# A change to a kernel

A Trainium2 kernel in Tile for eight cores. Each change is traced through the code before it is run; then its result is given, and at the end why.

## The kernel

This version passes the check below.

~~~python
import numpy as np
import concourse.bass as bass
from concourse import mybir
BF = mybir.dt.bfloat16
F32 = mybir.dt.float32
ALU = mybir.AluOpType
ACTF = mybir.ActivationFunctionType
AX = mybir.AxisListType
CORES = ("core_a", "core_b", "hbm")
GROUP = [list(range(8))]
def input_shard_spec():
    return {
        "L0_attn_x": (CORES, None, None),
        "L0_c": (CORES, None),
        "L0_ffn_first_linear": (CORES, None, None),
        "L0_ffn_second_linear": (CORES, None, None),
    }
def kernel(tc, ins, outs):
    nc = tc.nc
    out = outs[0]
    sb = tc.alloc_tile_pool(name="sb", bufs=1)
    wk = tc.alloc_tile_pool(name="wk", bufs=3)
    ps = tc.alloc_tile_pool(name="ps", bufs=1, space=bass.MemoryType.PSUM)
    def bank(tag, bufs, dt=F32, n=512):
        return ps.tile([128, n], dt, tag=tag, bufs=bufs, name=tag)
    x_sb = sb.tile([128, 4, 256], BF, name="x_sb")
    nc.sync.dma_start(out=x_sb[:], in_=ins["L0_attn_x"][0].rearrange("(c p) d -> p c d", p=128))
    rows = sb.tile([4, 256], BF, name="rows")
    for i, k in enumerate(["L0_c", "L0_attn_bq", "L0_attn_bk", "L0_attn_bv"]):
        src = ins[k][0:1, :] if k == "L0_c" else ins[k][:].unsqueeze(0)
        nc.scalar.dma_start(out=rows[i:i + 1, :], in_=src)
    bo_row = sb.tile([1, 256], BF, name="bo_row")
    nc.scalar.dma_start(out=bo_row[:], in_=ins["L0_attn_bo"][:].unsqueeze(0))
    wmod = sb.tile([128, 2, 1536], BF, name="wmod")
    wsrc = ins["L0_wmod"][:, :].rearrange("(k p) f -> p k f", p=128)
    nc.sync.dma_start(out=wmod[:, :, 0:512], in_=wsrc[:, :, 0:512])
    wn = {}
    for k in ["Wq", "Wk", "Wv", "Wo"]:
        t = sb.tile([128, 2, 256], BF, name=k + "_n")
        nc.scalar.dma_start(out=t[:], in_=ins["L0_attn_" + k][:, :].rearrange("(k p) f -> p k f", p=128))
        wn[k] = t
    w1n = sb.tile([128, 4, 256], BF, name="w1n")
    nc.sync.dma_start(out=w1n[:], in_=ins["L0_ffn_first_linear"][0].rearrange("(k p) f -> p k f", p=128))
    w2n = sb.tile([128, 2, 512], BF, name="w2n")
    nc.scalar.dma_start(out=w2n[:], in_=ins["L0_ffn_second_linear"][0].rearrange("(k p) f -> p k f", p=128))
    nc.sync.dma_start(out=wmod[:, :, 512:1536], in_=wsrc[:, :, 512:1536])
    emb = sb.tile([8, 256], BF, name="emb")
    nc.scalar.dma_start(out=emb[:], in_=ins["L0_ffn_expert_embeddings"][:, :])
    lt = nc.inline_tensor(np.tril(np.ones((8, 8), np.float32), -1), name="lt_table")
    ltm = sb.tile([1, 8], F32, name="ltm")
    pid = nc.sync.partition_id()
    nc.sync.dma_start(out=ltm[:], in_=lt[bass.ds(pid, 1), :])
    ident = sb.tile([128, 128], BF, name="ident")
    tri = sb.tile([128, 128], BF, name="tri")
    allones = sb.tile([128, 128], BF, name="allones")
    identf = sb.tile([128, 128], F32, name="identf")
    nc.gpsimd.memset(allones[:], 1.0)
    nc.gpsimd.affine_select(out=tri[:], in_=allones[:], compare_op=ALU.is_ge, fill=0.0, base=0,
                            pattern=[[1, 128]], channel_multiplier=-1)
    nc.gpsimd.affine_select(out=ident[:], in_=allones[:], compare_op=ALU.is_equal, fill=0.0, base=0,
                            pattern=[[1, 128]], channel_multiplier=-1)
    nc.vector.tensor_copy(identf[:], ident[:])
    par_np = np.zeros((128, 2), np.float32)
    p = np.arange(128)
    par_np[:, 0] = ((p // 16) % 2 == 0)
    par_np[:, 1] = ((p // 16) % 2 == 1)
    par_d = nc.inline_tensor(par_np, name="par_table")
    parm = sb.tile([128, 2], F32, name="parm")
    nc.gpsimd.dma_start(out=parm[:], in_=par_d[:, :])
    bd_np = np.zeros((128, 2, 8, 17), np.float32)
    for h in range(8):
        bd_np[16 * h:16 * h + 16, :, h, :] = 1.0
    bd_d = nc.inline_tensor(bd_np.reshape(128, 272), name="bd_table")
    bdm = sb.tile([128, 272], F32, name="bdm")
    nc.gpsimd.dma_start(out=bdm[:], in_=bd_d[:, :])
    wt_mine = sb.tile([128, 2, 1024], BF, name="wt_mine")
    wt_all = sb.tile([128, 8, 2048], BF, name="wt_all")
    cnt_all = sb.tile([1, 8, 8], F32, name="cnt_all")
    y_all = sb.tile([128, 8, 1024], BF, name="y_all")
    wT = {}
    for a, b in (("Wq", "Wk"), ("Wv", "Wo")):
        pt = bank("T", 2, BF, 1024)
        for n, k in enumerate((a, b)):
            for oc in range(2):
                for ic in range(2):
                    o = n * 512 + ic * 256 + oc * 128
                    nc.tensor.transpose(pt[:, o:o + 128], wn[k][:, oc, ic * 128:(ic + 1) * 128], ident[:])
        t = sb.tile([128, 2, 2, 256], BF, name=a + "T")
        nc.vector.tensor_copy(t[:].rearrange("p a b c -> p (a b c)"), pt[:])
        wT[a] = t[:, 0]
        wT[b] = t[:, 1]
    pc = bank("Y", 2)
    for k in range(2):
        nc.tensor.matmul(pc[:, 4 * k:4 * k + 4], lhsT=rows[:, k * 128:(k + 1) * 128], rhs=ident[0:4, 0:4], start=True, stop=True)
    cols = sb.tile([128, 2, 4], F32, name="cols")
    nc.vector.tensor_copy(cols[:].rearrange("p a b -> p (a b)"), pc[:, 0:8])
    bv_c = sb.tile([128, 2], BF, name="bv_c")
    nc.vector.tensor_copy(bv_c[:], cols[:, :, 3])
    sg = sb.tile([128, 2], F32, name="sg")
    nc.scalar.activation(sg[:], cols[:, :, 0], ACTF.Tanh, scale=0.5)
    nc.vector.tensor_scalar(sg[:], sg[:], 0.5, 0.5, ALU.mult, ALU.add)
    sc = sb.tile([128, 2], BF, name="sc")
    nc.vector.tensor_tensor(sc[:], sg[:], cols[:, :, 0], ALU.mult)
    scb = sb.tile([128, 2, 128], BF, name="scb")
    nc.vector.tensor_copy(scb[:], sc[:].unsqueeze(2).to_broadcast([128, 2, 128]))
    def mod_cols(i, pt, off):
        for m in range(2):
            for k in range(2):
                nc.tensor.matmul(pt[:, off + m:off + m + 1], lhsT=wmod[:, k, i * 256 + m * 128:i * 256 + (m + 1) * 128],
                                 rhs=sc[:, k:k + 1], start=(k == 0), stop=(k == 1))
    mods = sb.tile([128, 8], F32, name="mods")
    pm = bank("Y", 2)
    mod_cols(0, pm, 0)
    mod_cols(1, pm, 2)
    nc.vector.tensor_copy(mods[:, 0:2], pm[:, 0:2])
    nc.vector.tensor_scalar(mods[:, 2:4], pm[:, 2:4], 1.0, None, ALU.add)
    eps = 1e-5
    def ln_stats(src_ap, tag):
        st = wk.tile([128, 4, 6], F32, name=tag + "st")
        mv = wk.tile([128, 4, 2], F32, name=tag + "mv")
        return st, mv
    st1 = sb.tile([128, 4, 6], F32, name="st1")
    mv1 = sb.tile([128, 4, 2], F32, name="mv1")
    rs1 = sb.tile([128, 4], F32, name="rs1")
    xh = sb.tile([128, 4, 256], BF, name="xh")
    for c in range(4):
        nc.vector.bn_stats(st1[:, c], x_sb[:, c])
        nc.vector.bn_aggr(mv1[:, c], st1[:, c])
    nhalf = sb.tile([128, 4], F32, name="nhalf")
    nc.gpsimd.memset(nhalf[:], -0.5)
    nc.gpsimd.tensor_scalar(rs1[:], mv1[:, :, 1], eps, None, ALU.add)
    nc.gpsimd.tensor_tensor(rs1[:], rs1[:], nhalf[:], ALU.pow)
    hT = sb.tile([128, 2, 512], BF, name="hT")
    pth = bank("T", 2, BF, 1024)
    for c in range(4):
        nc.vector.tensor_scalar(xh[:, c], x_sb[:, c], mv1[:, c, 0:1], rs1[:, c:c + 1], ALU.subtract, ALU.mult)
        for k in range(2):
            nc.tensor.transpose(pth[:, k * 512 + c * 128:k * 512 + (c + 1) * 128], xh[:, c, k * 128:(k + 1) * 128], ident[:])
    for k in range(2):
        nc.vector.tensor_scalar(hT[:, k], pth[:, k * 512:(k + 1) * 512], mods[:, 2 + k:3 + k], mods[:, k:k + 1], ALU.mult, ALU.add)
    qT = sb.tile([128, 2, 512], BF, name="qT")
    qX = sb.tile([128, 2, 2, 512], BF, name="qX")
    kT = sb.tile([128, 2, 512], BF, name="kT")
    for which, dst, bi in (("Wk", kT, 2), ("Wq", qT, 1)):
        for m in range(2):
            pt = bank("A", 4)
            for k in range(2):
                nc.tensor.matmul(pt[:], lhsT=wT[which][:, k, m * 128:(m + 1) * 128], rhs=hT[:, k], start=(k == 0), stop=(k == 1))
            zr = wk.tile([128, 512], BF, name="zr")
            zm = wk.tile([128, 512], F32, name="zm")
            nc.scalar.activation(zr[:], pt[:], ACTF.Relu, bias=cols[:, m, bi:bi + 1])
            nc.vector.tensor_scalar(zm[:], pt[:], cols[:, m, bi:bi + 1], 0.0, ALU.add, ALU.min)
            nc.scalar.activation(zm[:], zm[:], ACTF.Exp)
            nc.vector.tensor_tensor(dst[:, m], zm[:], zr[:], ALU.add)
            if which == "Wq":
                for par in range(2):
                    nc.vector.tensor_scalar(qX[:, m, par], dst[:, m], parm[:, par:par + 1], None, ALU.mult)
    vA = sb.tile([128, 4, 16, 17], BF, name="vA")
    nc.gpsimd.memset(vA[:], 1.0)
    for c2 in range(2):
        pt = bank("A", 4)
        for cc_ in range(2):
            c = c2 * 2 + cc_
            for k in range(2):
                nc.tensor.matmul(pt[:, cc_ * 256:(cc_ + 1) * 256], lhsT=hT[:, k, c * 128:(c + 1) * 128], rhs=wT["Wv"][:, k],
                                 start=(k == 0), stop=(k == 1))
        nc.vector.tensor_copy(vA[:, c2 * 2:c2 * 2 + 2, :, 0:16], pt[:].rearrange("p (c h d) -> p c h d", c=2, h=16))
    kt = sb.tile([128, 3, 256], BF, name="kt")
    pk = bank("T", 2, BF, 1024)
    for c in range(3):
        for m in range(2):
            nc.tensor.transpose(pk[:, c * 256 + m * 128:c * 256 + (m + 1) * 128], kT[:, m, c * 128:(c + 1) * 128], ident[:])
    nc.vector.tensor_copy(kt[:].rearrange("p a b -> p (a b)"), pk[:, 0:768])
    Sb = sb.tile([128, 3, 272], BF, name="Sb")
    pS = bank("Y", 2)
    for c in range(3):
        for m in range(2):
            nc.tensor.matmul(pS[:, m * 136:(m + 1) * 136], lhsT=kt[:, c, m * 128:(m + 1) * 128],
                             rhs=vA[:, c, m * 8:(m + 1) * 8, :].rearrange("p h d -> p (h d)"),
                             start=(c == 0 and m == 0), stop=True, skip_group_check=True)
        nc.vector.tensor_tensor(Sb[:, c], pS[:, 0:272], bdm[:], ALU.mult)
    sT = sb.tile([128, 2, 8, 512], BF, name="sT")
    for c2 in range(2):
        for j in range(8):
            m, r = j // 4, 32 * (j % 4)
            pt = bank("A", 4)
            for ci in range(2):
                c = c2 * 2 + ci
                nc.tensor.matmul(pt[:, ci * 256:(ci + 1) * 256], lhsT=kT[r:r + 32, m, c * 128:(c + 1) * 128],
                                 rhs=qX[r:r + 32, m, :, c * 128:(c + 1) * 128], start=True, stop=True,
                                 tile_position=(r, 0))
            nc.vector.tensor_tensor(sT[:, c2, j].rearrange("p (b q) -> p b q", b=4), pt[:].rearrange("p (b q) -> p b q", b=4),
                                    tri[:].unsqueeze(1).to_broadcast([128, 4, 128]), ALU.mult)
    def gate(i, name):
        pt = bank("Y", 2)
        for k in range(2):
            nc.tensor.matmul(pt[:, 0:256], lhsT=scb[:, k], rhs=wmod[:, k, i * 256:(i + 1) * 256], start=(k == 0), stop=(k == 1))
        g = sb.tile([128, 256], F32, name=name)
        sgn = wk.tile([128, 256], F32, name="sgn")
        nc.vector.tensor_scalar(sgn[:], pt[:, 0:256], 0.0, 2.0, ALU.is_ge, ALU.mult)
        raw = wk.tile([128, 256], F32, name="raw")
        nc.vector.tensor_copy(raw[:], pt[:, 0:256])
        nc.vector.scalar_tensor_tensor(g[:], raw[:], -1.0, raw[:], ALU.mult, ALU.max)
        nc.vector.tensor_scalar(g[:], g[:], 0.25, None, ALU.max)
        nc.vector.scalar_tensor_tensor(g[:], sgn[:], -1.0, g[:], ALU.add, ALU.mult)
        return g
    ga = gate(2, "ga")
    gb = gate(5, "gb")
    WoG = sb.tile([128, 2, 256], BF, name="WoG")
    nc.vector.tensor_tensor(WoG[:], wT["Wo"], ga[:].unsqueeze(1).to_broadcast([128, 2, 256]), ALU.mult)
    pb = bank("Y", 2)
    for k in range(2):
        nc.tensor.matmul(pb[0:1, 0:256], lhsT=bv_c[:, k:k + 1], rhs=wT["Wo"][:, k], start=(k == 0), stop=False)
    nc.tensor.matmul(pb[0:1, 0:256], lhsT=allones[0:1, 0:1], rhs=bo_row[:], start=False, stop=True)
    boG = sb.tile([1, 256], BF, name="boG")
    nc.vector.tensor_tensor(boG[:], pb[0:1, 0:256], ga[0:1, :], ALU.mult)
    pm2 = bank("Y", 2)
    mod_cols(3, pm2, 0)
    mod_cols(4, pm2, 2)
    nc.vector.tensor_copy(mods[:, 4:6], pm2[:, 0:2])
    nc.vector.tensor_scalar(mods[:, 6:8], pm2[:, 2:4], 1.0, None, ALU.add)
    for half in range(2):
        pt = bank("T", 2, BF, 1024)
        for a in range(4):
            for b in range(2):
                if half == 0:
                    o, src = b * 512 + a * 128, w1n[:, a, b * 128:(b + 1) * 128]
                else:
                    o, src = a * 256 + b * 128, w2n[:, b, a * 128:(a + 1) * 128]
                nc.tensor.transpose(pt[:, o:o + 128], src, ident[:])
        nc.scalar.copy(wt_mine[:, half], pt[:])
    with tc.collective(replica_groups=GROUP, shared_outs=[wt_all[:]], sems=1) as cc:
        inc = cc.remote_dma_broadcast_einops(wt_all[:], wt_mine[:].rearrange("p a b -> p (a b)"), remote_sem=cc.sems[0],
                                             repeat="R p f -> S p R f")
        cc.wait_inc(cc.sems[0], inc, acquire=[wt_all[:]])
    x1 = sb.tile([128, 4, 256], F32, name="x1")
    st2 = sb.tile([128, 4, 6], F32, name="st2")
    mv2 = sb.tile([128, 4, 2], F32, name="mv2")
    rs2 = sb.tile([128, 4], F32, name="rs2")
    h2T = sb.tile([128, 2, 512], BF, name="h2T")
    h2F = sb.tile([128, 2, 512], F32, name="h2F")
    for c in range(4):
        pn = bank("Y", 2)
        first = True
        if c > 0:
            for m in range(2):
                nc.tensor.matmul(pn[:, m * 136:(m + 1) * 136], lhsT=qT[:, m, c * 128:(c + 1) * 128],
                                 rhs=Sb[:, c - 1, m * 136:(m + 1) * 136], start=first, stop=False, skip_group_check=True)
                first = False
        for hh in range(16):
            j, par = hh // 2, hh % 2
            o = ((c % 2) * 2 + par) * 128
            nc.tensor.matmul(pn[:, hh * 17:(hh + 1) * 17], lhsT=sT[:, c // 2, j, o:o + 128], rhs=vA[:, c, hh, :],
                             start=first, stop=(hh == 15), skip_group_check=True)
            first = False
        nd = pn[:, 0:272].rearrange("p (h d) -> p h d", d=17)
        rd = wk.tile([128, 16], F32, name="rd")
        nc.vector.reciprocal(rd[:], nd[:, :, 16])
        o_sb = wk.tile([128, 16, 16], BF, name="o_sb")
        nc.vector.tensor_tensor(o_sb[:], nd[:, :, 0:16], rd[:].unsqueeze(2).to_broadcast([128, 16, 16]), ALU.mult)
        po = bank("T", 2, BF, 1024)
        of = o_sb[:].rearrange("p h d -> p (h d)")
        for k in range(2):
            nc.tensor.transpose(po[:, k * 128:(k + 1) * 128], of[:, k * 128:(k + 1) * 128], ident[:])
        oT = wk.tile([128, 256], BF, name="oT")
        nc.scalar.copy(oT[:], po[:, 0:256])
        pw = bank("A", 4)
        for k in range(2):
            nc.tensor.matmul(pw[:, 0:256], lhsT=oT[:, k * 128:(k + 1) * 128], rhs=WoG[:, k], start=(k == 0), stop=False)
        nc.tensor.matmul(pw[:, 0:256], lhsT=allones[0:1, :], rhs=boG[:], start=False, stop=True)
        nc.vector.tensor_tensor(x1[:, c], pw[:, 0:256], x_sb[:, c], ALU.add)
        nc.vector.bn_stats(st2[:, c], x1[:, c])
        nc.vector.bn_aggr(mv2[:, c], st2[:, c])
        nc.gpsimd.tensor_scalar(rs2[:, c:c + 1], mv2[:, c, 1:2], eps, None, ALU.add)
        nc.gpsimd.tensor_tensor(rs2[:, c:c + 1], rs2[:, c:c + 1], nhalf[:, 0:1], ALU.pow)
        xf = wk.tile([128, 256], F32, name="xf")
        nc.vector.tensor_scalar(xf[:], x1[:, c], mv2[:, c, 0:1], rs2[:, c:c + 1], ALU.subtract, ALU.mult)
        pf = bank("A", 4)
        for k in range(2):
            nc.tensor.transpose(pf[:, k * 128:(k + 1) * 128], xf[:, k * 128:(k + 1) * 128], identf[:])
            nc.scalar.activation(h2F[:, k, c * 128:(c + 1) * 128], pf[:, k * 128:(k + 1) * 128], ACTF.Identity,
                                 scale=mods[:, 6 + k:7 + k], bias=mods[:, 4 + k:5 + k])
        nc.gpsimd.tensor_copy(h2T[:, :, c * 128:(c + 1) * 128], h2F[:, :, c * 128:(c + 1) * 128])
    pe_ = bank("Y", 2)
    for k in range(2):
        nc.tensor.matmul(pe_[:, 8 * k:8 * k + 8], lhsT=emb[:, k * 128:(k + 1) * 128], rhs=ident[0:8, 0:8], start=True, stop=True)
    embT = sb.tile([128, 2, 8], F32, name="embT")
    nc.vector.tensor_copy(embT[:].rearrange("p a b -> p (a b)"), pe_[:, 0:16])
    pl = bank("Y", 2)
    for c in range(4):
        for k in range(2):
            nc.tensor.matmul(pl[:, c * 8:(c + 1) * 8], lhsT=h2F[:, k, c * 128:(c + 1) * 128], rhs=embT[:, k], start=(k == 0), stop=(k == 1))
    dt_ = sb.tile([128, 4, 8], F32, name="dots")
    nc.vector.tensor_copy(dt_[:].rearrange("p a b -> p (a b)"), pl[:, 0:32])
    m8 = sb.tile([128, 4, 8], F32, name="m8")
    for c in range(4):
        nc.vector.max(m8[:, c], dt_[:, c])
    ex = sb.tile([128, 4, 8], F32, name="ex")
    mk = sb.tile([128, 4, 8], F32, name="mk")
    nc.vector.tensor_tensor(ex[:], dt_[:], m8[:, :, 0:1].to_broadcast([128, 4, 8]), ALU.subtract)
    nc.vector.tensor_tensor(mk[:], dt_[:], m8[:, :, 1:2].to_broadcast([128, 4, 8]), ALU.is_ge)
    nc.scalar.activation(ex[:], ex[:], ACTF.Exp)
    nc.vector.tensor_tensor(ex[:], ex[:], mk[:], ALU.mult)
    es = sb.tile([128, 4], F32, name="es")
    nc.vector.tensor_reduce(es[:], ex[:], AX.X, ALU.add)
    nc.vector.reciprocal(es[:], es[:])
    wts = sb.tile([128, 4, 8], F32, name="wts")
    nc.vector.tensor_tensor(wts[:], ex[:], es[:].unsqueeze(2).to_broadcast([128, 4, 8]), ALU.mult)
    on = sb.tile([128, 4, 8], BF, name="on")
    nc.vector.tensor_scalar(on[:], wts[:], 0.0, None, ALU.is_gt)
    pq = bank("Y", 2)
    for c in range(4):
        nc.tensor.matmul(pq[0:1, 64:72], lhsT=allones[:, 0:1], rhs=on[:, c], start=(c == 0), stop=(c == 3))
    cnt = sb.tile([1, 8], F32, name="cnt")
    nc.vector.tensor_copy(cnt[:], pq[0:1, 64:72])
    with tc.collective(replica_groups=GROUP, shared_outs=[cnt_all[:]], sems=1) as cc:
        inc = cc.remote_dma_broadcast_einops(cnt_all[:], cnt[:], remote_sem=cc.sems[0], repeat="R p f -> S p R f")
        cc.wait_inc(cc.sems[0], inc, acquire=[cnt_all[:]])
    cm = sb.tile([1, 8, 8], F32, name="cm")
    nc.vector.tensor_tensor(cm[:], cnt_all[:].rearrange("p r e -> p e r"), ltm[:].unsqueeze(1).to_broadcast([1, 8, 8]), ALU.mult)
    base = sb.tile([1, 8], F32, name="base")
    nc.vector.tensor_reduce(base[:], cm[:], AX.X, ALU.add)
    onesf = sb.tile([1, 128], F32, name="onesf")
    nc.vector.memset(onesf[:], 1.0)
    pcu = bank("Y", 2)
    nc.tensor.matmul(pcu[:, 0:32], lhsT=tri[:], rhs=on[:].rearrange("p a b -> p (a b)"), start=True, stop=False, skip_group_check=True)
    for c in range(3):
        for d in range(c + 1, 4):
            nc.tensor.matmul(pcu[:, d * 8:(d + 1) * 8], lhsT=allones[:], rhs=on[:, c], start=False, stop=False, skip_group_check=True)
    for c in range(4):
        nc.tensor.matmul(pcu[:, c * 8:(c + 1) * 8], lhsT=onesf[:], rhs=base[:], start=False, stop=(c == 3), skip_group_check=True)
    wkp = sb.tile([128, 4, 8], BF, name="wkp")
    nc.vector.scalar_tensor_tensor(wkp[:].rearrange("p a b -> p (a b)"), pcu[:, 0:32], 512.0, wts[:].rearrange("p a b -> p (a b)"),
                                   ALU.is_le, ALU.mult)
    py = [bank("Y", 2) for _ in range(2)]
    for e in range(8):
        pwb = bank("T", 2)
        for c in range(4):
            nc.tensor.matmul(pwb[:, c * 128:(c + 1) * 128], lhsT=wkp[:, c, e:e + 1].to_broadcast([128, 128]), rhs=ident[:], start=True, stop=True)
        hs = wk.tile([128, 2, 512], BF, name="hs")
        for k in range(2):
            nc.vector.tensor_tensor(hs[:, k], pwb[:], h2T[:, k], ALU.mult)
        it = wk.tile([128, 4, 512], BF, name="it")
        w1T = wt_all[:, e, 0:1024].rearrange("p (k i) -> p k i", k=2)
        w2T = wt_all[:, e, 1024:2048].rearrange("p (k h) -> p k h", k=4)
        for i in range(4):
            pi = bank("A", 4)
            for k in range(2):
                nc.tensor.matmul(pi[:], lhsT=w1T[:, k, i * 128:(i + 1) * 128], rhs=hs[:, k], start=(k == 0), stop=(k == 1))
            if i % 2 == 0 or (e + i) % 4 == 1:
                nc.scalar.activation(it[:, i], pi[:], ACTF.Relu)
            else:
                nc.vector.tensor_scalar(it[:, i], pi[:], 0.0, None, ALU.max)
        for c in range(4):
            for i in range(4):
                nc.tensor.matmul(py[c // 2][:, (c % 2) * 256:(c % 2 + 1) * 256], lhsT=it[:, i, c * 128:(c + 1) * 128], rhs=w2T[:, i],
                                 start=(e == 0 and i == 0 and c % 2 == 0), stop=(e == 7 and i == 3), skip_group_check=True)
    yo = sb.tile([128, 4, 256], BF, name="yo")
    for c in range(4):
        tt = wk.tile([128, 256], F32, name="tt")
        nc.vector.tensor_tensor(tt[:], py[c // 2][:, (c % 2) * 256:(c % 2 + 1) * 256], gb[:], ALU.mult)
        nc.vector.tensor_tensor(yo[:, c], tt[:], x1[:, c], ALU.add)
    with tc.collective(replica_groups=GROUP, shared_outs=[y_all[:]], sems=1) as cc:
        inc = cc.remote_dma_broadcast_einops(y_all[:], yo[:].rearrange("p a b -> p (a b)"), remote_sem=cc.sems[0], repeat="R p f -> S p R f")
        cc.wait_inc(cc.sems[0], inc, acquire=[y_all[:]])
    for i, eng in enumerate([nc.sync, nc.scalar]):
        for r in range(i * 4, i * 4 + 4):
            eng.dma_start(out=out[r].rearrange("(c p) d -> p c d", p=128), in_=y_all[:, r].rearrange("p (c d) -> p c d", c=4))
    ps.release()
    wk.release()
    sb.release()
~~~

## The check

Each version is built for the chip and then run in the instruction-level simulator with its race detector on. The run must end, and the outputs must be finite and agree with the reference within bounds. A version can fail by a data race, a semaphore race, a deadlock, NaN or inf, wrong values, a read of memory that it has not written, or a refusal by the build. The simulator fills memory that was never written with NaN and refuses most reads of bytes that still belong to an earlier tile. Tile gives a tile its slot at its first write; tiles of one tag take their slots in the order in which the code first writes them, while other ready work may be reordered; a deadlock over slots is found when the kernel is built.

## Change 1, to the kernel above

~~~diff
--- before.py
+++ after.py
@@ -24,85 +24,103 @@
     def bank(tag, bufs, dt=F32, n=512):
         return ps.tile([128, n], dt, tag=tag, bufs=bufs, name=tag)
     x_sb = sb.tile([128, 4, 256], BF, name="x_sb")
-    nc.sync.dma_start(out=x_sb[:], in_=ins["L0_attn_x"][0].rearrange("(c p) d -> p c d", p=128))
-    rows = sb.tile([4, 256], BF, name="rows")
-    for i, k in enumerate(["L0_c", "L0_attn_bq", "L0_attn_bk", "L0_attn_bv"]):
-        src = ins[k][0:1, :] if k == "L0_c" else ins[k][:].unsqueeze(0)
-        nc.scalar.dma_start(out=rows[i:i + 1, :], in_=src)
-    bo_row = sb.tile([1, 256], BF, name="bo_row")
-    nc.scalar.dma_start(out=bo_row[:], in_=ins["L0_attn_bo"][:].unsqueeze(0))
+    xsrc = ins["L0_attn_x"][0].rearrange("(c p) d -> p c d", p=128)
+    nc.sync.dma_start(out=x_sb[:], in_=xsrc)
+    rows = sb.tile([5, 256], BF, name="rows")
+    nc.gpsimd.dma_start(out=rows[0:1, :], in_=ins["L0_c"][0:1, :])
+    for i, k in enumerate(["bq", "bk", "bv", "bo"]):
+        nc.gpsimd.dma_start(out=rows[i + 1:i + 2, :], in_=ins["L0_attn_" + k][:].unsqueeze(0))
     wmod = sb.tile([128, 2, 1536], BF, name="wmod")
     wsrc = ins["L0_wmod"][:, :].rearrange("(k p) f -> p k f", p=128)
-    nc.sync.dma_start(out=wmod[:, :, 0:512], in_=wsrc[:, :, 0:512])
     wn = {}
     for k in ["Wq", "Wk", "Wv", "Wo"]:
-        t = sb.tile([128, 2, 256], BF, name=k + "_n")
-        nc.scalar.dma_start(out=t[:], in_=ins["L0_attn_" + k][:, :].rearrange("(k p) f -> p k f", p=128))
-        wn[k] = t
+        wn[k] = sb.tile([128, 2, 256], BF, name=k + "_n")
+    def load_w(eng, k):
+        eng.dma_start(out=wn[k][:], in_=ins["L0_attn_" + k][:, :].rearrange("(k p) f -> p k f", p=128))
+    load_w(nc.scalar, "Wk")
+    load_w(nc.sync, "Wq")
+    nc.scalar.dma_start(out=wmod[:, :, 0:512], in_=wsrc[:, :, 0:512])
+    load_w(nc.sync, "Wv")
+    load_w(nc.sync, "Wo")
+    nc.sync.dma_start(out=wmod[:, :, 512:1536], in_=wsrc[:, :, 512:1536])
     w1n = sb.tile([128, 4, 256], BF, name="w1n")
     nc.sync.dma_start(out=w1n[:], in_=ins["L0_ffn_first_linear"][0].rearrange("(k p) f -> p k f", p=128))
     w2n = sb.tile([128, 2, 512], BF, name="w2n")
-    nc.scalar.dma_start(out=w2n[:], in_=ins["L0_ffn_second_linear"][0].rearrange("(k p) f -> p k f", p=128))
-    nc.sync.dma_start(out=wmod[:, :, 512:1536], in_=wsrc[:, :, 512:1536])
+    nc.sync.dma_start(out=w2n[:], in_=ins["L0_ffn_second_linear"][0].rearrange("(k p) f -> p k f", p=128))
     emb = sb.tile([8, 256], BF, name="emb")
-    nc.scalar.dma_start(out=emb[:], in_=ins["L0_ffn_expert_embeddings"][:, :])
+    nc.sync.dma_start(out=emb[:], in_=ins["L0_ffn_expert_embeddings"][:, :])
     lt = nc.inline_tensor(np.tril(np.ones((8, 8), np.float32), -1), name="lt_table")
     ltm = sb.tile([1, 8], F32, name="ltm")
     pid = nc.sync.partition_id()
     nc.sync.dma_start(out=ltm[:], in_=lt[bass.ds(pid, 1), :])
+    nc.scalar.preload_act_table_set("natural_log_exp_and_others")
     ident = sb.tile([128, 128], BF, name="ident")
     tri = sb.tile([128, 128], BF, name="tri")
     allones = sb.tile([128, 128], BF, name="allones")
     identf = sb.tile([128, 128], F32, name="identf")
-    nc.gpsimd.memset(allones[:], 1.0)
+    epsc = sb.tile([128, 1], F32, name="epsc")
+    nc.vector.memset(allones[:], 1.0)
+    nc.vector.memset(epsc[:], 1e-5)
+    nc.gpsimd.affine_select(out=ident[:], in_=allones[:], compare_op=ALU.is_equal, fill=0.0, base=0,
+                            pattern=[[1, 128]], channel_multiplier=-1)
     nc.gpsimd.affine_select(out=tri[:], in_=allones[:], compare_op=ALU.is_ge, fill=0.0, base=0,
                             pattern=[[1, 128]], channel_multiplier=-1)
-    nc.gpsimd.affine_select(out=ident[:], in_=allones[:], compare_op=ALU.is_equal, fill=0.0, base=0,
-                            pattern=[[1, 128]], channel_multiplier=-1)
-    nc.vector.tensor_copy(identf[:], ident[:])
+    nc.gpsimd.tensor_copy(identf[:], ident[:])
     par_np = np.zeros((128, 2), np.float32)
     p = np.arange(128)
     par_np[:, 0] = ((p // 16) % 2 == 0)
     par_np[:, 1] = ((p // 16) % 2 == 1)
-    par_d = nc.inline_tensor(par_np, name="par_table")
-    parm = sb.tile([128, 2], F32, name="parm")
-    nc.gpsimd.dma_start(out=parm[:], in_=par_d[:, :])
     bd_np = np.zeros((128, 2, 8, 17), np.float32)
     for h in range(8):
         bd_np[16 * h:16 * h + 16, :, h, :] = 1.0
-    bd_d = nc.inline_tensor(bd_np.reshape(128, 272), name="bd_table")
-    bdm = sb.tile([128, 272], F32, name="bdm")
-    nc.gpsimd.dma_start(out=bdm[:], in_=bd_d[:, :])
+    cst_d = nc.inline_tensor(np.concatenate([par_np, bd_np.reshape(128, 272)], axis=1), name="cst_table")
+    cst = sb.tile([128, 274], F32, name="cst")
+    nc.gpsimd.dma_start(out=cst[:], in_=cst_d[:, :])
+    parm = cst[:, 0:2]
+    bdm = cst[:, 2:274]
+    vA = sb.tile([128, 4, 16, 17], BF, name="vA")
+    nc.gpsimd.memset(vA[:], 1.0)
     wt_mine = sb.tile([128, 2, 1024], BF, name="wt_mine")
     wt_all = sb.tile([128, 8, 2048], BF, name="wt_all")
     cnt_all = sb.tile([1, 8, 8], F32, name="cnt_all")
     y_all = sb.tile([128, 8, 1024], BF, name="y_all")
+    st1 = sb.tile([128, 4, 6], F32, name="st1")
+    mv1 = sb.tile([128, 4, 2], F32, name="mv1")
+    rs1 = sb.tile([128, 4], F32, name="rs1")
+    xh = sb.tile([128, 4, 256], BF, name="xh")
+    for c in range(4):
+        nc.vector.bn_stats(st1[:, c], x_sb[:, c])
+        nc.vector.bn_aggr(mv1[:, c], st1[:, c])
+    nc.scalar.activation(rs1[:], mv1[:, :, 1], ACTF.Ln, bias=epsc[:])
+    nc.scalar.activation(rs1[:], rs1[:], ACTF.Exp, scale=-0.5)
     wT = {}
-    for a, b in (("Wq", "Wk"), ("Wv", "Wo")):
+    def trans_w(ks, copy):
         pt = bank("T", 2, BF, 1024)
-        for n, k in enumerate((a, b)):
+        for n, k in enumerate(ks):
             for oc in range(2):
                 for ic in range(2):
                     o = n * 512 + ic * 256 + oc * 128
                     nc.tensor.transpose(pt[:, o:o + 128], wn[k][:, oc, ic * 128:(ic + 1) * 128], ident[:])
-        t = sb.tile([128, 2, 2, 256], BF, name=a + "T")
-        nc.vector.tensor_copy(t[:].rearrange("p a b c -> p (a b c)"), pt[:])
-        wT[a] = t[:, 0]
-        wT[b] = t[:, 1]
+        t = sb.tile([128, 2, 2, 256], BF, name=ks[0] + "T")
+        copy(t[:].rearrange("p a b c -> p (a b c)"), pt[:])
+        for n, k in enumerate(ks):
+            wT[k] = t[:, n]
+    trans_w(("Wk", "Wq"), nc.scalar.copy)
     pc = bank("Y", 2)
     for k in range(2):
-        nc.tensor.matmul(pc[:, 4 * k:4 * k + 4], lhsT=rows[:, k * 128:(k + 1) * 128], rhs=ident[0:4, 0:4], start=True, stop=True)
+        nc.tensor.matmul(pc[:, 4 * k:4 * k + 4], lhsT=rows[0:4, k * 128:(k + 1) * 128], rhs=ident[0:4, 0:4], start=True, stop=True)
     cols = sb.tile([128, 2, 4], F32, name="cols")
     nc.vector.tensor_copy(cols[:].rearrange("p a b -> p (a b)"), pc[:, 0:8])
-    bv_c = sb.tile([128, 2], BF, name="bv_c")
-    nc.vector.tensor_copy(bv_c[:], cols[:, :, 3])
+    bcol = sb.tile([128, 2, 2, 2], F32, name="bcol")
+    nc.vector.tensor_scalar(bcol[:, :, :, 0], cols[:, :, 1:3], -1.0, None, ALU.mult)
+    nc.vector.tensor_scalar(bcol[:, :, :, 1], cols[:, :, 1:3], 1.0, None, ALU.add)
     sg = sb.tile([128, 2], F32, name="sg")
-    nc.scalar.activation(sg[:], cols[:, :, 0], ACTF.Tanh, scale=0.5)
-    nc.vector.tensor_scalar(sg[:], sg[:], 0.5, 0.5, ALU.mult, ALU.add)
+    nc.vector.tensor_scalar(sg[:], cols[:, :, 0], -1.0, 80.0, ALU.mult, ALU.min)
+    nc.scalar.activation(sg[:], sg[:], ACTF.Exp)
+    nc.vector.tensor_scalar(sg[:], sg[:], 1.0, None, ALU.add)
+    nc.vector.reciprocal(sg[:], sg[:])
     sc = sb.tile([128, 2], BF, name="sc")
     nc.vector.tensor_tensor(sc[:], sg[:], cols[:, :, 0], ALU.mult)
-    scb = sb.tile([128, 2, 128], BF, name="scb")
-    nc.vector.tensor_copy(scb[:], sc[:].unsqueeze(2).to_broadcast([128, 2, 128]))
     def mod_cols(i, pt, off):
         for m in range(2):
             for k in range(2):
@@ -114,49 +132,55 @@
     mod_cols(1, pm, 2)
     nc.vector.tensor_copy(mods[:, 0:2], pm[:, 0:2])
     nc.vector.tensor_scalar(mods[:, 2:4], pm[:, 2:4], 1.0, None, ALU.add)
-    eps = 1e-5
-    def ln_stats(src_ap, tag):
-        st = wk.tile([128, 4, 6], F32, name=tag + "st")
-        mv = wk.tile([128, 4, 2], F32, name=tag + "mv")
-        return st, mv
-    st1 = sb.tile([128, 4, 6], F32, name="st1")
-    mv1 = sb.tile([128, 4, 2], F32, name="mv1")
-    rs1 = sb.tile([128, 4], F32, name="rs1")
-    xh = sb.tile([128, 4, 256], BF, name="xh")
+    hT = sb.tile([128, 2, 512], BF, name="hT")
+    pth = [bank("T", 2, BF, 1024)[:, 0:512] for _ in range(2)]
     for c in range(4):
-        nc.vector.bn_stats(st1[:, c], x_sb[:, c])
-        nc.vector.bn_aggr(mv1[:, c], st1[:, c])
-    nhalf = sb.tile([128, 4], F32, name="nhalf")
-    nc.gpsimd.memset(nhalf[:], -0.5)
-    nc.gpsimd.tensor_scalar(rs1[:], mv1[:, :, 1], eps, None, ALU.add)
-    nc.gpsimd.tensor_tensor(rs1[:], rs1[:], nhalf[:], ALU.pow)
-    hT = sb.tile([128, 2, 512], BF, name="hT")
-    pth = bank("T", 2, BF, 1024)
-    for c in range(4):
-        nc.vector.tensor_scalar(xh[:, c], x_sb[:, c], mv1[:, c, 0:1], rs1[:, c:c + 1], ALU.subtract, ALU.mult)
-        for k in range(2):
-            nc.tensor.transpose(pth[:, k * 512 + c * 128:k * 512 + (c + 1) * 128], xh[:, c, k * 128:(k + 1) * 128], ident[:])
-    for k in range(2):
-        nc.vector.tensor_scalar(hT[:, k], pth[:, k * 512:(k + 1) * 512], mods[:, 2 + k:3 + k], mods[:, k:k + 1], ALU.mult, ALU.add)
+        eng = nc.vector if c % 2 == 0 else nc.gpsimd
+        eng.tensor_scalar(xh[:, c], x_sb[:, c], mv1[:, c, 0:1], rs1[:, c:c + 1], ALU.subtract, ALU.mult)
+        for k in range(2):
+            nc.tensor.transpose(pth[k][:, c * 128:(c + 1) * 128], xh[:, c, k * 128:(k + 1) * 128], ident[:])
+    nc.vector.tensor_scalar(hT[:, 0], pth[0], mods[:, 2:3], mods[:, 0:1], ALU.mult, ALU.add)
+    nc.scalar.activation(hT[:, 1], pth[1], ACTF.Identity, scale=mods[:, 3:4], bias=mods[:, 1:2])
     qT = sb.tile([128, 2, 512], BF, name="qT")
     qX = sb.tile([128, 2, 2, 512], BF, name="qX")
     kT = sb.tile([128, 2, 512], BF, name="kT")
-    for which, dst, bi in (("Wk", kT, 2), ("Wq", qT, 1)):
-        for m in range(2):
-            pt = bank("A", 4)
-            for k in range(2):
-                nc.tensor.matmul(pt[:], lhsT=wT[which][:, k, m * 128:(m + 1) * 128], rhs=hT[:, k], start=(k == 0), stop=(k == 1))
-            zr = wk.tile([128, 512], BF, name="zr")
-            zm = wk.tile([128, 512], F32, name="zm")
-            nc.scalar.activation(zr[:], pt[:], ACTF.Relu, bias=cols[:, m, bi:bi + 1])
-            nc.vector.tensor_scalar(zm[:], pt[:], cols[:, m, bi:bi + 1], 0.0, ALU.add, ALU.min)
-            nc.scalar.activation(zm[:], zm[:], ACTF.Exp)
-            nc.vector.tensor_tensor(dst[:, m], zm[:], zr[:], ALU.add)
-            if which == "Wq":
-                for par in range(2):
-                    nc.vector.tensor_scalar(qX[:, m, par], dst[:, m], parm[:, par:par + 1], None, ALU.mult)
-    vA = sb.tile([128, 4, 16, 17], BF, name="vA")
-    nc.gpsimd.memset(vA[:], 1.0)
+    kt = sb.tile([128, 3, 256], BF, name="kt")
+    sT = sb.tile([128, 2, 8, 512], BF, name="sT")
+    def proj_phi(which, m):
+        dst, bi = (kT, 1) if which == "Wk" else (qT, 0)
+        pt = bank("A", 4)
+        for k in range(2):
+            nc.tensor.matmul(pt[:], lhsT=wT[which][:, k, m * 128:(m + 1) * 128], rhs=hT[:, k], start=(k == 0), stop=(k == 1))
+        nz = wk.tile([128, 512], F32, name="nz")
+        ez = wk.tile([128, 512], BF, name="ez")
+        nc.scalar.activation(nz[:], pt[:], ACTF.Relu, scale=-1.0, bias=bcol[:, m, bi, 0:1])
+        nc.scalar.activation(ez[:], nz[:], ACTF.Exp, scale=-1.0)
+        nc.vector.scalar_tensor_tensor(dst[:, m], pt[:], bcol[:, m, bi, 1:2], ez[:], ALU.add, ALU.max)
+        if which == "Wq":
+            for par in range(2):
+                nc.gpsimd.tensor_scalar(qX[:, m, par], dst[:, m], parm[:, par:par + 1], None, ALU.mult)
+    def score(c2, j, path):
+        m, r = j // 4, 32 * (j % 4)
+        pt = bank("A", 4)
+        for ci in range(2):
+            c = c2 * 2 + ci
+            nc.tensor.matmul(pt[:, ci * 256:(ci + 1) * 256], lhsT=kT[r:r + 32, m, c * 128:(c + 1) * 128],
+                             rhs=qX[r:r + 32, m, :, c * 128:(c + 1) * 128], start=True, stop=True,
+                             tile_position=(r, 0))
+        d = sT[:, c2, j].rearrange("p (b q) -> p b q", b=4)
+        trib = tri[:].unsqueeze(1).to_broadcast([128, 4, 128])
+        if path == 0:
+            nc.vector.tensor_tensor(d, pt[:].rearrange("p (b q) -> p b q", b=4), trib, ALU.mult)
+        else:
+            nc.scalar.copy(sT[:, c2, j], pt[:])
+            nc.gpsimd.tensor_tensor(d, d, trib, ALU.mult)
+    proj_phi("Wk", 0)
+    proj_phi("Wq", 0)
+    trans_w(("Wv", "Wo"), nc.vector.tensor_copy)
+    proj_phi("Wk", 1)
+    proj_phi("Wq", 1)
+    for j in range(4):
+        score(0, j, j % 2)
     for c2 in range(2):
         pt = bank("A", 4)
         for cc_ in range(2):
@@ -164,13 +188,14 @@
             for k in range(2):
                 nc.tensor.matmul(pt[:, cc_ * 256:(cc_ + 1) * 256], lhsT=hT[:, k, c * 128:(c + 1) * 128], rhs=wT["Wv"][:, k],
                                  start=(k == 0), stop=(k == 1))
-        nc.vector.tensor_copy(vA[:, c2 * 2:c2 * 2 + 2, :, 0:16], pt[:].rearrange("p (c h d) -> p c h d", c=2, h=16))
-    kt = sb.tile([128, 3, 256], BF, name="kt")
+        nc.scalar.copy(vA[:, c2 * 2:c2 * 2 + 2, :, 0:16], pt[:].rearrange("p (c h d) -> p c h d", c=2, h=16))
+    for j in range(4, 8):
+        score(0, j, j % 2)
     pk = bank("T", 2, BF, 1024)
     for c in range(3):
         for m in range(2):
             nc.tensor.transpose(pk[:, c * 256 + m * 128:c * 256 + (m + 1) * 128], kT[:, m, c * 128:(c + 1) * 128], ident[:])
-    nc.vector.tensor_copy(kt[:].rearrange("p a b -> p (a b)"), pk[:, 0:768])
+    nc.scalar.copy(kt[:].rearrange("p a b -> p (a b)"), pk[:, 0:768])
     Sb = sb.tile([128, 3, 272], BF, name="Sb")
     pS = bank("Y", 2)
     for c in range(3):
@@ -178,40 +203,33 @@
             nc.tensor.matmul(pS[:, m * 136:(m + 1) * 136], lhsT=kt[:, c, m * 128:(m + 1) * 128],
                              rhs=vA[:, c, m * 8:(m + 1) * 8, :].rearrange("p h d -> p (h d)"),
                              start=(c == 0 and m == 0), stop=True, skip_group_check=True)
-        nc.vector.tensor_tensor(Sb[:, c], pS[:, 0:272], bdm[:], ALU.mult)
-    sT = sb.tile([128, 2, 8, 512], BF, name="sT")
-    for c2 in range(2):
-        for j in range(8):
-            m, r = j // 4, 32 * (j % 4)
-            pt = bank("A", 4)
-            for ci in range(2):
-                c = c2 * 2 + ci
-                nc.tensor.matmul(pt[:, ci * 256:(ci + 1) * 256], lhsT=kT[r:r + 32, m, c * 128:(c + 1) * 128],
-                                 rhs=qX[r:r + 32, m, :, c * 128:(c + 1) * 128], start=True, stop=True,
-                                 tile_position=(r, 0))
-            nc.vector.tensor_tensor(sT[:, c2, j].rearrange("p (b q) -> p b q", b=4), pt[:].rearrange("p (b q) -> p b q", b=4),
-                                    tri[:].unsqueeze(1).to_broadcast([128, 4, 128]), ALU.mult)
+        nc.vector.tensor_tensor(Sb[:, c], pS[:, 0:272], bdm, ALU.mult)
+    scb = sb.tile([128, 2, 128], BF, name="scb")
+    nc.gpsimd.tensor_copy(scb[:], sc[:].unsqueeze(2).to_broadcast([128, 2, 128]))
+    bv_c = sb.tile([128, 2], BF, name="bv_c")
+    nc.gpsimd.tensor_copy(bv_c[:], cols[:, :, 3])
     def gate(i, name):
         pt = bank("Y", 2)
         for k in range(2):
             nc.tensor.matmul(pt[:, 0:256], lhsT=scb[:, k], rhs=wmod[:, k, i * 256:(i + 1) * 256], start=(k == 0), stop=(k == 1))
         g = sb.tile([128, 256], F32, name=name)
-        sgn = wk.tile([128, 256], F32, name="sgn")
-        nc.vector.tensor_scalar(sgn[:], pt[:, 0:256], 0.0, 2.0, ALU.is_ge, ALU.mult)
         raw = wk.tile([128, 256], F32, name="raw")
-        nc.vector.tensor_copy(raw[:], pt[:, 0:256])
-        nc.vector.scalar_tensor_tensor(g[:], raw[:], -1.0, raw[:], ALU.mult, ALU.max)
-        nc.vector.tensor_scalar(g[:], g[:], 0.25, None, ALU.max)
-        nc.vector.scalar_tensor_tensor(g[:], sgn[:], -1.0, g[:], ALU.add, ALU.mult)
+        neg = wk.tile([128, 256], F32, name="neg")
+        nc.scalar.copy(raw[:], pt[:, 0:256])
+        nc.gpsimd.tensor_scalar(neg[:], raw[:], -1.0, None, ALU.mult)
+        nc.gpsimd.tensor_tensor(neg[:], neg[:], raw[:], ALU.max)
+        nc.gpsimd.tensor_scalar(neg[:], neg[:], 0.25, None, ALU.max)
+        nc.gpsimd.tensor_scalar(raw[:], raw[:], 0.0, 2.0, ALU.is_ge, ALU.mult)
+        nc.gpsimd.tensor_scalar(raw[:], raw[:], -1.0, None, ALU.add)
+        nc.gpsimd.tensor_tensor(g[:], raw[:], neg[:], ALU.mult)
         return g
     ga = gate(2, "ga")
-    gb = gate(5, "gb")
     WoG = sb.tile([128, 2, 256], BF, name="WoG")
-    nc.vector.tensor_tensor(WoG[:], wT["Wo"], ga[:].unsqueeze(1).to_broadcast([128, 2, 256]), ALU.mult)
+    nc.gpsimd.tensor_tensor(WoG[:], wT["Wo"], ga[:].unsqueeze(1).to_broadcast([128, 2, 256]), ALU.mult)
     pb = bank("Y", 2)
     for k in range(2):
         nc.tensor.matmul(pb[0:1, 0:256], lhsT=bv_c[:, k:k + 1], rhs=wT["Wo"][:, k], start=(k == 0), stop=False)
-    nc.tensor.matmul(pb[0:1, 0:256], lhsT=allones[0:1, 0:1], rhs=bo_row[:], start=False, stop=True)
+    nc.tensor.matmul(pb[0:1, 0:256], lhsT=ident[0:5, 4:5], rhs=rows[:], start=False, stop=True)
     boG = sb.tile([1, 256], BF, name="boG")
     nc.vector.tensor_tensor(boG[:], pb[0:1, 0:256], ga[0:1, :], ALU.mult)
     pm2 = bank("Y", 2)
@@ -219,27 +237,26 @@
     mod_cols(4, pm2, 2)
     nc.vector.tensor_copy(mods[:, 4:6], pm2[:, 0:2])
     nc.vector.tensor_scalar(mods[:, 6:8], pm2[:, 2:4], 1.0, None, ALU.add)
-    for half in range(2):
-        pt = bank("T", 2, BF, 1024)
-        for a in range(4):
-            for b in range(2):
-                if half == 0:
-                    o, src = b * 512 + a * 128, w1n[:, a, b * 128:(b + 1) * 128]
-                else:
-                    o, src = a * 256 + b * 128, w2n[:, b, a * 128:(a + 1) * 128]
-                nc.tensor.transpose(pt[:, o:o + 128], src, ident[:])
-        nc.scalar.copy(wt_mine[:, half], pt[:])
-    with tc.collective(replica_groups=GROUP, shared_outs=[wt_all[:]], sems=1) as cc:
-        inc = cc.remote_dma_broadcast_einops(wt_all[:], wt_mine[:].rearrange("p a b -> p (a b)"), remote_sem=cc.sems[0],
-                                             repeat="R p f -> S p R f")
-        cc.wait_inc(cc.sems[0], inc, acquire=[wt_all[:]])
+    pe_ = bank("Y", 2)
+    for k in range(2):
+        nc.tensor.matmul(pe_[:, 8 * k:8 * k + 8], lhsT=emb[:, k * 128:(k + 1) * 128], rhs=ident[0:8, 0:8], start=True, stop=True)
+    embT = sb.tile([128, 2, 8], F32, name="embT")
+    nc.vector.tensor_copy(embT[:].rearrange("p a b -> p (a b)"), pe_[:, 0:16])
     x1 = sb.tile([128, 4, 256], F32, name="x1")
     st2 = sb.tile([128, 4, 6], F32, name="st2")
     mv2 = sb.tile([128, 4, 2], F32, name="mv2")
     rs2 = sb.tile([128, 4], F32, name="rs2")
     h2T = sb.tile([128, 2, 512], BF, name="h2T")
     h2F = sb.tile([128, 2, 512], F32, name="h2F")
-    for c in range(4):
+    dt_ = sb.tile([128, 4, 8], F32, name="dots")
+    m8 = sb.tile([128, 4, 8], F32, name="m8")
+    ex = sb.tile([128, 4, 8], F32, name="ex")
+    mk = sb.tile([128, 4, 8], F32, name="mk")
+    es = sb.tile([128, 4], F32, name="es")
+    wts = sb.tile([128, 4, 8], F32, name="wts")
+    on = sb.tile([128, 4, 8], BF, name="on")
+    o_sbs = {}
+    def stage_num(c):
         pn = bank("Y", 2)
         first = True
         if c > 0:
@@ -258,56 +275,80 @@
         nc.vector.reciprocal(rd[:], nd[:, :, 16])
         o_sb = wk.tile([128, 16, 16], BF, name="o_sb")
         nc.vector.tensor_tensor(o_sb[:], nd[:, :, 0:16], rd[:].unsqueeze(2).to_broadcast([128, 16, 16]), ALU.mult)
+        o_sbs[c] = o_sb[:].rearrange("p h d -> p (h d)")
+    def stage_wo(c):
         po = bank("T", 2, BF, 1024)
-        of = o_sb[:].rearrange("p h d -> p (h d)")
-        for k in range(2):
-            nc.tensor.transpose(po[:, k * 128:(k + 1) * 128], of[:, k * 128:(k + 1) * 128], ident[:])
+        for k in range(2):
+            nc.tensor.transpose(po[:, k * 128:(k + 1) * 128], o_sbs[c][:, k * 128:(k + 1) * 128], ident[:])
         oT = wk.tile([128, 256], BF, name="oT")
         nc.scalar.copy(oT[:], po[:, 0:256])
         pw = bank("A", 4)
-        for k in range(2):
-            nc.tensor.matmul(pw[:, 0:256], lhsT=oT[:, k * 128:(k + 1) * 128], rhs=WoG[:, k], start=(k == 0), stop=False)
-        nc.tensor.matmul(pw[:, 0:256], lhsT=allones[0:1, :], rhs=boG[:], start=False, stop=True)
+        nc.tensor.matmul(pw[:, 0:256], lhsT=allones[0:1, :], rhs=boG[:], start=True, stop=False)
+        for k in range(2):
+            nc.tensor.matmul(pw[:, 0:256], lhsT=oT[:, k * 128:(k + 1) * 128], rhs=WoG[:, k], start=False, stop=(k == 1))
         nc.vector.tensor_tensor(x1[:, c], pw[:, 0:256], x_sb[:, c], ALU.add)
         nc.vector.bn_stats(st2[:, c], x1[:, c])
         nc.vector.bn_aggr(mv2[:, c], st2[:, c])
-        nc.gpsimd.tensor_scalar(rs2[:, c:c + 1], mv2[:, c, 1:2], eps, None, ALU.add)
-        nc.gpsimd.tensor_tensor(rs2[:, c:c + 1], rs2[:, c:c + 1], nhalf[:, 0:1], ALU.pow)
+        nc.scalar.activation(rs2[:, c:c + 1], mv2[:, c, 1:2], ACTF.Ln, bias=epsc[:])
+        nc.scalar.activation(rs2[:, c:c + 1], rs2[:, c:c + 1], ACTF.Exp, scale=-0.5)
+    def stage_ln(c):
         xf = wk.tile([128, 256], F32, name="xf")
         nc.vector.tensor_scalar(xf[:], x1[:, c], mv2[:, c, 0:1], rs2[:, c:c + 1], ALU.subtract, ALU.mult)
         pf = bank("A", 4)
         for k in range(2):
             nc.tensor.transpose(pf[:, k * 128:(k + 1) * 128], xf[:, k * 128:(k + 1) * 128], identf[:])
+        for k in range(2):
             nc.scalar.activation(h2F[:, k, c * 128:(c + 1) * 128], pf[:, k * 128:(k + 1) * 128], ACTF.Identity,
                                  scale=mods[:, 6 + k:7 + k], bias=mods[:, 4 + k:5 + k])
         nc.gpsimd.tensor_copy(h2T[:, :, c * 128:(c + 1) * 128], h2F[:, :, c * 128:(c + 1) * 128])
-    pe_ = bank("Y", 2)
-    for k in range(2):
-        nc.tensor.matmul(pe_[:, 8 * k:8 * k + 8], lhsT=emb[:, k * 128:(k + 1) * 128], rhs=ident[0:8, 0:8], start=True, stop=True)
-    embT = sb.tile([128, 2, 8], F32, name="embT")
-    nc.vector.tensor_copy(embT[:].rearrange("p a b -> p (a b)"), pe_[:, 0:16])
-    pl = bank("Y", 2)
-    for c in range(4):
-        for k in range(2):
-            nc.tensor.matmul(pl[:, c * 8:(c + 1) * 8], lhsT=h2F[:, k, c * 128:(c + 1) * 128], rhs=embT[:, k], start=(k == 0), stop=(k == 1))
-    dt_ = sb.tile([128, 4, 8], F32, name="dots")
-    nc.vector.tensor_copy(dt_[:].rearrange("p a b -> p (a b)"), pl[:, 0:32])
-    m8 = sb.tile([128, 4, 8], F32, name="m8")
-    for c in range(4):
+    def stage_route(c):
+        pl = bank("Y", 2)
+        for k in range(2):
+            nc.tensor.matmul(pl[:, 0:8], lhsT=h2F[:, k, c * 128:(c + 1) * 128], rhs=embT[:, k], start=(k == 0), stop=(k == 1))
+        nc.vector.tensor_copy(dt_[:, c], pl[:, 0:8])
         nc.vector.max(m8[:, c], dt_[:, c])
-    ex = sb.tile([128, 4, 8], F32, name="ex")
-    mk = sb.tile([128, 4, 8], F32, name="mk")
-    nc.vector.tensor_tensor(ex[:], dt_[:], m8[:, :, 0:1].to_broadcast([128, 4, 8]), ALU.subtract)
-    nc.vector.tensor_tensor(mk[:], dt_[:], m8[:, :, 1:2].to_broadcast([128, 4, 8]), ALU.is_ge)
-    nc.scalar.activation(ex[:], ex[:], ACTF.Exp)
-    nc.vector.tensor_tensor(ex[:], ex[:], mk[:], ALU.mult)
-    es = sb.tile([128, 4], F32, name="es")
-    nc.vector.tensor_reduce(es[:], ex[:], AX.X, ALU.add)
-    nc.vector.reciprocal(es[:], es[:])
-    wts = sb.tile([128, 4, 8], F32, name="wts")
-    nc.vector.tensor_tensor(wts[:], ex[:], es[:].unsqueeze(2).to_broadcast([128, 4, 8]), ALU.mult)
-    on = sb.tile([128, 4, 8], BF, name="on")
-    nc.vector.tensor_scalar(on[:], wts[:], 0.0, None, ALU.is_gt)
+        nc.vector.tensor_scalar(ex[:, c], dt_[:, c], m8[:, c, 0:1], None, ALU.subtract)
+        nc.vector.tensor_scalar(mk[:, c], dt_[:, c], m8[:, c, 1:2], None, ALU.is_ge)
+        nc.scalar.activation(ex[:, c], ex[:, c], ACTF.Exp)
+        nc.vector.tensor_tensor(ex[:, c], ex[:, c], mk[:, c], ALU.mult)
+        nc.vector.tensor_reduce(es[:, c:c + 1], ex[:, c], AX.X, ALU.add)
+        nc.vector.tensor_scalar(wts[:, c], ex[:, c], es[:, c:c + 1], None, ALU.divide)
+        nc.vector.tensor_scalar(on[:, c], wts[:, c], 0.0, None, ALU.is_gt)
+    stage_num(0)
+    for j in range(4):
+        score(1, j, j % 2)
+    stage_num(1)
+    stage_wo(0)
+    for j in range(4, 8):
+        score(1, j, j % 2)
+    stage_wo(1)
+    stage_ln(0)
+    stage_num(2)
+    stage_ln(1)
+    stage_route(0)
+    stage_num(3)
+    stage_wo(2)
+    stage_route(1)
+    stage_wo(3)
+    stage_ln(2)
+    stage_ln(3)
+    stage_route(2)
+    stage_route(3)
+    for half in range(2):
+        pt = bank("T", 2, BF, 1024)
+        for a in range(4):
+            for b in range(2):
+                if half == 0:
+                    o, src = b * 512 + a * 128, w1n[:, a, b * 128:(b + 1) * 128]
+                else:
+                    o, src = a * 256 + b * 128, w2n[:, b, a * 128:(a + 1) * 128]
+                nc.tensor.transpose(pt[:, o:o + 128], src, ident[:])
+        nc.scalar.copy(wt_mine[:, half], pt[:])
+    with tc.collective(replica_groups=GROUP, shared_outs=[wt_all[:]], sems=1) as cc:
+        inc = cc.remote_dma_broadcast_einops(wt_all[:], wt_mine[:].rearrange("p a b -> p (a b)"), remote_sem=cc.sems[0],
+                                             repeat="R p f -> S p R f")
+        cc.wait_inc(cc.sems[0], inc, acquire=[wt_all[:]])
+    gb = gate(5, "gb")
     pq = bank("Y", 2)
     for c in range(4):
         nc.tensor.matmul(pq[0:1, 64:72], lhsT=allones[:, 0:1], rhs=on[:, c], start=(c == 0), stop=(c == 3))
~~~

### Trace

1. Hunks in order.
- Loads: `rows` grows to [5,256] with `bo` as row 4 and `bo_row` goes. Weight loads move between queues. A table preload is added. `epsc` is new, `cst` [128,274] merges `parm` and `bdm`, and the `vA` memset moves up.
- LN1: `rs1` comes from Ln then Exp on ScalarE. `trans_w` replaces the weight loop. `bcol` is new, and the sigmoid is built from Exp.
- `pth` becomes two T banks. `proj_phi` and `score` become functions, with part of the masking on GpSimd.
- `gate`, `scb`, `bv_c` and `WoG` move to GpSimd. `pb` reads `rows`.
- The attention tail is split into `stage_num`, `stage_wo`, `stage_ln` and `stage_route`. The weight broadcast and `gb` move after routing.

2. Are all rows of `rows` written before use? Row 0 takes `L0_c`, and `rows[i + 1:i + 2, :]` for i=0..3 takes bq, bk, bv, bo in rows 1..4. The transpose uses `rows[0:4, ...]` with `ident[0:4, 0:4]`, so cols index 0=c, 1=bq, 2=bk, 3=bv, as before. The new term `lhsT=ident[0:5, 4:5], rhs=rows[:]` has K=5, M=1; column 4 of the identity has its one at row 4, so it adds bo alone. The other rows hold finite loaded data, so zero times them adds nothing. Both operands start at partition 0.

3. Do the split loads cover every tile? `wmod` gets 0:512 from the scalar queue and 512:1536 from sync, disjoint ranges. Wk, Wq, Wv, Wo each have one `load_w`. `cst` concatenates 2+272=274 columns, and `parm = cst[:, 0:2]`, `bdm = cst[:, 2:274]` cut at the same place. The call site drops its index (`bdm, ALU.mult`), which suits a view. Column 16 of each `vA` head is set by the memset; the later `nc.scalar.copy(vA[:, ..., 0:16], ...)` leaves it alone.

4. Do removed names survive? `bo_row`, `nhalf`, `eps`, `ln_stats` and `sgn` have no remaining reader: the tail reads `wts`, `on`, `ltm`, `h2T`, `x1`, `gb`, `tri`, `allones`, `ident`, `wt_all`. All are still assigned, `gb` by `gb = gate(5, "gb")` before the expert loop.

5. LN1: `activation(rs1, mv1[:, :, 1], Ln, bias=epsc)` then `Exp, scale=-0.5` gives exp(-0.5 ln(var+eps)), the inverse root. `epsc` is written by a VectorE memset. The preload names `natural_log_exp_and_others`; the Trainium skill (ScalarE: Activation LUTs) states that this set holds both exp and ln, and that cheap functions such as Relu and Copy are filler in every set. The precision budget is a few hundred ULP, around 1e-5 relative, below bf16 rounding in the attention. The signature of the preload call is not printed.

6. Sigmoid: min(-c, 80), exp, plus 1, reciprocal, times c. The clamp keeps exp(80) near 5e34, finite in fp32. This equals the old tanh form.

7. phi: is max a correct substitute for the old sum? `nz = Relu(-pt - b)`, since `bcol[..., 0]` = -b. `ez = exp(-nz)` = exp(min(z,0)). Then max(pt + (b+1), ez). For z=2: max(3, 1)=3, old 1+2=3. For z=-1: max(0, 0.368)=0.368, old the same. Index: `cols[:, :, 1:3]` puts bq at bi=0 and bk at bi=1, matching `(kT, 1) ... else (qT, 0)`. The DVE instruction has one PSUM tensor input, `pt`; `ez` is SBUF and the scalar is a pointer.

8. T banks: bufs 2. First writes: Wk/Wq in slot 0, `pth[0]` in slot 1, `pth[1]` in slot 0 after the ScalarE copy, then Wv/Wo in slot 1 after `hT[:, 0]`, `pk` in slot 0 after `hT[:, 1]`. Does a reader of `pth` sit behind the Wv/Wo tile? No; the hT lines depend on `mods` and `pth` only, and `mods` comes from `pm` in tag Y. Each later `po` is read by its `oT` copy within the stage. No cycle appears.

9. Y banks: pc, pm, pS, ga's bank, pb, pm2, pe_, then pn(0), pn(1), pn(2), pl(0), pn(3), pl(1), pl(2), pl(3), gb's, pq, pcu, py pair. Is any held over two later allocations? pn is finished by `o_sb` in the same stage, and pl by the copy to `dt_`. `pb` is read by `boG`, which needs `ga`; ga's bank frees at `nc.scalar.copy(raw[:], pt[:, 0:256])`. Fine. Tag A: each `pt`, `pw`, `pf` has its reader in the same function; 4 slots suffice. PSUM stays 2+2+4 banks.

10. Do row tiles share a bank? `score` uses one `r` per `pt`, and both ci matmuls use that r. The next j takes another slot, and reuse comes after the reader. Two row tiles never write one bank together.

11. GpSimd operands, since it cannot touch PSUM: `xh` reads `x_sb`, `mv1`, `rs1`; `qX` reads `dst`, `parm`; path 1 of `score` reads `sT` after the ScalarE copy; `gate` reads `raw` and `neg`; `WoG` reads `wT["Wo"]` and `ga`; `scb` and `bv_c` read `sc` and `cols`. All SBUF. The in-place `d, d, trib` multiply maps each element onto itself. Consecutive Pool instructions such as `neg` are same-partition, so the Q7 cross-core warning does not bite, and Tile supplies the waits.

12. Gate arithmetic: neg=-raw, max gives |raw|, floor 0.25; raw becomes 2·(raw>=0)-1; the product equals the old one. `neg` reads raw before raw is overwritten; a tracked WAR orders that.

13. Stage order: num0, scores c2=1 j0-3, num1, wo0, scores j4-7, wo1, ln0, num2, ln1, route0, num3, wo2, route1, wo3, ln2, ln3, route2, route3. num0 and num1 need `sT[:, 0]` for all j, written by both earlier score loops; num2 needs `sT[:, 1]` complete, which holds. `o_sbs` has at most two live of three slots. route(c) always follows ln(c), which follows wo(c). `embT` is written before.

14. Accumulation: `pw` now starts with the bias, `start=True`, and ends at k=1. `pl[:, 0:8]` starts at k=0 in its own bank. `pS` and `pn` keep one start per bank, so columns not yet written overwrite.

15. Routing: `divide` by `es` replaces reciprocal and multiply. `es` is at least 1 because the largest entry is exp(0), so no division by zero. `dt_ - m8[:, c, 0:1]` matches the old broadcast.

16. Collective: `wt_mine` is filled by two copies before the send, and readers of `wt_all` come after the `acquire`. Each collective has its own `cc.sems`. Nothing touches `wt_all` earlier. In SBUF the new `epsc` and `bcol` add tens of bytes, and `bo_row` and `nhalf` go.

17. Weighing: no fault follows from the printed lines. The riskiest new access is the five-row `rows[:]` matmul with the offset identity column, closed by `rows[i + 1:i + 2, :]` filling all rows. Residual risk is in builder acceptance of the preload call and of `ALU.divide` with a pointer scalar, neither printed. The forecast is a pass.

Verdict before the run: it passes the check (chance of passing: 86 in 100).

### Result

The version was refused by the build.

~~~text
AssertionError: tensor_tensor on nc.gpsimd: max with in0 dt.float32, in1 dt.float32 and out dt.float32 has no Pool-engine datapath: with a floating-point out the Pool engine runs only pow, or add, subtract and mult on floating-point inputs (neuron-cc: NCC_IBIR766 "the Pool engine only supports pow/add/subtract/mult for float TensorTensor", or NCC_IXCG966 / NCC_IXCG083 when in0 is a 32- or 64-bit integer); use nc.vector.tensor_tensor
~~~

## Trying a fix

The message refuses one `tensor_tensor` on `nc.gpsimd`: op max, in0, in1 and out all float32. With a floating-point output the Pool engine runs pow, or add, subtract and mult on floating-point inputs. Change 1 rewrote `gate` and put `nc.gpsimd.tensor_tensor(neg[:], neg[:], raw[:], ALU.max)` there, on two F32 tiles; steps 11 and 12 of the trace tested its memory space and its arithmetic, not its op. The other two-tensor operations on GpSimd, in `score`, the last line of `gate` and `WoG`, are all `ALU.mult` on floats and are within the rule. One repair is to form max(-raw, raw) on an engine with that op. The message names VectorE, and both operands lie in SBUF from partition 0, so moving this line alone keeps the rest of the gate on GpSimd.

~~~diff
--- before.py
+++ after.py
@@ -218,5 +218,5 @@
         nc.scalar.copy(raw[:], pt[:, 0:256])
         nc.gpsimd.tensor_scalar(neg[:], raw[:], -1.0, None, ALU.mult)
-        nc.gpsimd.tensor_tensor(neg[:], neg[:], raw[:], ALU.max)
+        nc.vector.tensor_tensor(neg[:], neg[:], raw[:], ALU.max)
         nc.gpsimd.tensor_scalar(neg[:], neg[:], 0.25, None, ALU.max)
         nc.gpsimd.tensor_scalar(raw[:], raw[:], 0.0, 2.0, ALU.is_ge, ALU.mult)
~~~

VectorE has the max path, and the values stay the same. Tile orders the line after the GpSimd negation and before the 0.25 floor, and the later overwrite of `raw` waits for this read. No tile or slot is added. The refusal may have hidden a second one: the `tensor_scalar` lines with max and is_ge on GpSimd, the `ALU.divide` in `stage_route`, or the table preload. The message restricts only the two-tensor form, so a pass is likelier. Chance of passing: 80 in 100.

The patched version stopped with an error in the simulator.

~~~text
concourse.bass_interp.WorkerFailure: Worker process crashed during simulation: 1 (exit code 1), 2 (exit code 1), 3 (exit code 1), 4 (exit code 1), 5 (exit code 1), 6 (exit code 1), 7 (exit code 1), 8 (exit code 1)
Worker 1 raised NotImplementedError: DVE TensorScalarPtr wait:S[DVE_88]>=67 out=[dt.float32@wts_391_set:[[32, 128], [1, 8]]] in=[dt.float32@ex_388_set:[[32, 128], [1, 8]], dt.float32@es_390_set:[[4, 128], [1, 1]]] op0=AluOpType.divide reverse0=False op1=AluOpType.bypass reverse1=False apply_transpose=False is_tensor_scalar_addr=False is_scalar_tensor_tensor=False is_tensor_tensor_scan=False negate_second_output=False  update:S[DVE_88]++1 layer=timed_kernel: divide has no VectorE implementation on trn2 (neuron-cc rejects it); use GpSimd
(The other workers' errors are in this exception's `raised`, and on stderr.)
~~~

### A second try, on top of the first

The first fault is gone: the build accepts the moved `max`, and the run now shows a second fault that it hid. The simulator stops at a VectorE TensorScalarPtr with `op0` divide, output `wts`, inputs `ex` and the [128, 1] operand `es`, and says that divide has no VectorE implementation on trn2. That is the `wts[:, c]` line of `stage_route`, where change 1 replaced reciprocal and multiply by one `ALU.divide`; step 15 of the trace checked only the arithmetic. It is the only divide in the kernel. One repair is to supply ex/es with operations that VectorE runs. `nc.vector.reciprocal` of the four-column `es` slice, then `ALU.mult`, does so and keeps the per-chunk staging. Reciprocal and multiply already ran on VectorE in the passing kernel.

~~~diff
--- before.py
+++ after.py
@@ -313,5 +313,6 @@
         nc.vector.tensor_tensor(ex[:, c], ex[:, c], mk[:, c], ALU.mult)
         nc.vector.tensor_reduce(es[:, c:c + 1], ex[:, c], AX.X, ALU.add)
-        nc.vector.tensor_scalar(wts[:, c], ex[:, c], es[:, c:c + 1], None, ALU.divide)
+        nc.vector.reciprocal(es[:, c:c + 1], es[:, c:c + 1])
+        nc.vector.tensor_scalar(wts[:, c], ex[:, c], es[:, c:c + 1], None, ALU.mult)
         nc.vector.tensor_scalar(on[:, c], wts[:, c], 0.0, None, ALU.is_gt)
     stage_num(0)
~~~

Both replacement operations run on VectorE in the passing kernel, and `es` is at least 1, so the quotient is finite. The in-place reciprocal is ordered after the reduction and before the multiply, and no later line reads `es`. No tile is added. The build is already passed, so what remains is numerical closeness and anything after routing: the moved collective and `gate(5, "gb")`. Values match the earlier formulas closely, which favours a pass. Chance of passing: 86 in 100.

The patched version passed the check.

The run confirms both repairs together: the patched version builds and passes, though it was not run on a chip. It cures the fault for the check and gives up only the GpSimd placement of one maximum and the single-instruction divide. The second cause speaks of "the four-column `es` slice"; `es[:, c:c + 1]` is one column of a four-column tile. No other printed line needs mending.

## Why change 1 failed

The first rule comes from the build's message: the Pool engine's two-tensor form has a short list of operations on floating-point data, and a maximum is not on it. Before the change the absolute value was formed by `nc.vector.scalar_tensor_tensor(g[:], raw[:], -1.0, raw[:], ALU.mult, ALU.max)`, which VectorE ran.

The second rule comes from the simulator's message: VectorE cannot divide on trn2. The old `nc.vector.reciprocal(es[:], es[:])` and multiply kept clear of it.

On a chip. The build refuses this version, so no program exists and nothing reaches a chip.

The trace in hindsight. Step 11 fell short: what it says is true, but it left out the check that mattered. It found "All SBUF" and never asked which ALU operation each Pool instruction runs or on what dtype. Step 12 then walked through the maximum ("max gives |raw|") as arithmetic, without asking whether GpSimd can execute it. The printed lines showed the operation and its dtype; the rule against it is printed only in the message. Every other GpSimd `tensor_tensor` in the change uses `ALU.mult`, and the two in the old kernel used `ALU.pow`, so this was the only operation of its kind.

Step 17 put the remaining doubt on the preload call and on `ALU.divide`. The preload line stays in the patched version, which passed. The doubt about `divide` was well placed, but expected the objection from the builder: the first try was built with the divide in it, and the simulator stopped at it. Step 15 had accepted that line on its arithmetic alone.

To carry over. When a change moves or rewrites elementwise work, check each instruction by engine, operation and dtype as well as by memory and arithmetic: by the messages, a floating-point two-tensor `max` is refused on GpSimd, and `divide` has no VectorE implementation on trn2.
